# A change to a kernel

A Trainium2 kernel in raw Bass. Each change is traced through the code before it is run; then its result is given, and at the end why.

## The inputs

From the reference program:

~~~python
kernel_name = 'mk_recurrent_d2_jaxref_r8_8e54d6'
~~~

The reference program's inputs, by name, type and shape:

~~~text
L0_attn_x: float32 [4, 512, 128]
L0_attn_w_q: float32 [128, 128]
L0_attn_b_q: float32 [128]
L0_attn_w_k: float32 [128, 128]
L0_attn_b_k: float32 [128]
L0_attn_w_v: float32 [128, 32]
L0_attn_b_v: float32 [32]
L0_attn_rms_q_w: float32 [8]
L0_attn_rms_k_w: float32 [8]
L0_attn_w_o: float32 [128, 128]
L0_attn_b_o: float32 [128]
L0_ffn_gate_w: float32 [128, 8]
L0_ffn_gate_b: float32 [8]
L0_ffn_w1: float32 [8, 128, 512]
L0_ffn_b1: float32 [8, 512]
L0_ffn_w2: float32 [8, 512, 128]
L0_ffn_b2: float32 [8, 128]
L1_attn_ln1_g: float32 [128]
L1_attn_ln1_b: float32 [128]
L1_attn_wq: float32 [128, 128]
L1_attn_bq: float32 [128]
L1_attn_wk: float32 [128, 128]
L1_attn_bk: float32 [128]
L1_attn_wv: float32 [128, 128]
L1_attn_bv: float32 [128]
L1_attn_wproj: float32 [128, 128]
L1_attn_bproj: float32 [128]
L1_attn_ln2_g: float32 [128]
L1_attn_ln2_b: float32 [128]
L1_attn_w1: float32 [128, 512]
L1_attn_b1: float32 [512]
L1_attn_w2: float32 [512, 128]
L1_attn_b2: float32 [128]
L1_ffn_gate_w: float32 [8, 128]
L1_ffn_gate_b: float32 [8]
L1_ffn_expert_bias: float32 [8]
L1_ffn_w1: float32 [8, 128, 512]
L1_ffn_b1: float32 [8, 512]
L1_ffn_w2: float32 [8, 512, 128]
L1_ffn_b2: float32 [8, 128]
~~~

## The kernel

This version passes the check below. Parts that the changes do not touch are left out, as marked.

~~~python
from contextlib import ExitStack
import concourse.bass as bass
import numpy as np
from concourse import mybir
F32 = mybir.dt.float32
BF16 = mybir.dt.bfloat16
ALU = mybir.AluOpType
ACT = mybir.ActivationFunctionType
AX = mybir.AxisListType
P = 128
D = 128
B, T = 4, 512
NT = T // P
NTT = B * NT
H, HD = 16, 8
NU = T // 64
# ... lines 17 to 24 stand in the diff
SPLIT = 6 * HD
BIG = 1e10
LN_EPS = 1e-5
RMS_EPS = 1.1920929e-07
BLOBS = {
    "first": (("ident", P), ("L0_wqk", 2 * P), ("sel", 64), ("L0_gw", NE), ("L0_bqk", 2), ("L0_rms", 2)),
    "second": (("iota8", NTT * NE), ("cnst", 2 * P + NTT + NXT + NE + NE * NE), ("L0_gb", NE), ("L0_wv", 32), ("L0_bv", 32),
               ("L0_wo", D), ("L0_bo", D), ("tab", 12)),
    "third": (("L1_wqk", 2 * P), ("L1_wv", D), ("L1_wo", D), ("L1_bo", D), ("L1_gw", NE), ("L1_gb", NE), ("L1_eb", NE),
              ("L1_mw1", DF), ("L1_mw2", DF), ("L1_mb2", D), ("L1_bqk", 2), ("L1_bv", 1), ("L1_mb1", FC), ("L1_ln", 4)),
# ... lines 35 to 41 left out
GROUP_AT = [at(1, 4), at(1, 6), at(1, 8), at(1, 10), at(2, 1), at(2, 3), at(2, 5), at(2, 7), at(2, 9), at(3, 0), at(3, 2), at(3, 4),
            at(7, 2), at(7, 4), at(7, 6), at(7, 8), at(7, 10), at(8, 1), at(8, 3), at(8, 5), at(8, 7), at(8, 9), at(9, 0), at(9, 2)]
GROUP = {s: g for g, s in enumerate(GROUP_AT)}
# ... lines 45 to 47 left out
JOIN = {s: c for c, s in enumerate(JOIN_AT)}
PROJECT_AT = [at(4, 5), at(5, 1), at(6, 0), at(7, 0)]
ROUTE_AT = at(6, 6)
class Steps:
    def __init__(self, eng, sem):
        self.eng, self.sem, self.n = eng, sem, 0
    def __call__(self, ins):
        self.n += 1
        ins.then_inc(self.sem, 1)
        self.eng.wait_ge(self.sem, self.n)
# ... lines 58 to 60 left out
    def meet(self):
        self.eng.wait_ge(self.sem, self.n)
class Bank:
    def __init__(self):
        self.held = None
    def take(self, eng, freed_by, count):
        if self.held is not None:
            eng.wait_ge(*self.held)
        self.held = (freed_by, count)
def flat(t):
    return t[:, :, :].rearrange("p n e -> p (n e)")
def block_kernel(nc, a, out, dbg):
    with ExitStack() as ctx:
        def sb(name, shape, dt=F32):
            return ctx.enter_context(nc.sbuf_tensor(name, shape, dt))
        def sem(name):
            return ctx.enter_context(nc.semaphore(name))
        ps_score = ctx.enter_context(nc.psum_tensor("ps_score", [P, 2, 1024], F32))
        ps_turn = ctx.enter_context(nc.psum_tensor("ps_turn", [P, 2, 512], F32))
        ps_proj = ctx.enter_context(nc.psum_tensor("ps_proj", [P, 2, 512], F32))
        SLOT = [ps_score[:, n, :] for n in range(2)]
        EX, ED, CT, M = ps_turn[:, 0, :], ps_turn[:, 1, :], ps_proj[:, 0, :], ps_proj[:, 1, :]
        blob = {}
        W = {}
        for name, fields in BLOBS.items():
            dt = BF16 if name in ("masks", "edges") else F32
            blob[name] = sb(name, [P, sum(n for _, n in fields)], dt)
            lo = 0
            for field, n in fields:
                W[field] = blob[name][:, lo:lo + n]
                lo += n
# ... lines 92 to 100 left out
        tile_no = W["cnst"][:, P + NTT:P + NTT + NXT]
        tile_before = W["cnst"][:, P + NTT + NXT:2 * P + NTT + NXT]
        tile_sum = W["cnst"][:, 2 * P + NTT + NXT:2 * P + NTT + NXT + NE]
# ... lines 104 to 112 left out
        moe = sb("moe", [P, NTT * D])
# ... lines 114 to 174 left out
        wblock = sb("wblock", [P, WS, WB])
        w1, b1s = wblock[:, :, 0:DF], wblock[:, :, DF:DF + FC]
        w2, b2r = wblock[:, :, DF + FC:2 * DF + FC], wblock[:, :, 2 * DF + FC:WB]
        hT = xn[:, 0:2 * T].rearrange("p (n k) -> p n k", n=2)
        xg = sb("xg", [P, WS, D])
        xgT = sb("xgT", [P, 2, P])
        ys = sb("ys", [P, 4, D])
# ... lines 182 to 190 left out
        reached = left[:, 2 * P:2 * P + NXT * NE].rearrange("p (j e) -> p j e", e=NE)
        expertf = sb("expertf", [P, NXT])
        expert = sb("expert", [P, NXT], mybir.dt.int32)
        sorted_x = nc.dram_tensor("sorted_x", (NXT * P, D), F32, kind="Internal").ap()
        sorted_y = nc.dram_tensor("sorted_y", (NXT * P, D), F32, kind="Internal").ap()
# ... lines 196 to 207 left out
        hidden = q2raw[:, :].rearrange("p (c n) -> p c n", c=FC)
# ... lines 209 to 211 left out
        for p in PERIODS:
            for k in range(STEPS):
# ... lines 214 to 219 left out
                if 0 <= p - 7 < B and k in (6, 7):
                    UNITS.append(("up", 1, p - 7, k - 6))
        PLACE = {unit: n % 2 for n, unit in enumerate(UNITS)}
# ... lines 223 to 227 left out
        made = sem("constants_made")
        filled = sem("filled")
# ... lines 230 to 250 left out
        stored = sem("stored")
        def pack(eng, dst, parts, terms, done, n, loaded):
            for s in range(3):
                eng.wait_ge(done, n + s + 1)
                for m, part in enumerate(terms):
                    if part == s:
                        for par in range(2):
                            r = 64 * par + HD * m
                            eng.dma_start(dst[r:r + HD, :, :], parts[64 * par:64 * par + 64, s, :]).then_inc(loaded, 16)
# ... lines 260 to 264 left out
            nc.vector.tensor_copy(parts[:, 1, :], left_).then_inc(done, 1)
            dv.wait_ge(done, n + 2)
            nc.vector.tensor_tensor(parts[:, 2, :], left_, parts[:, 1, :], ALU.subtract).then_inc(done, 1)
# ... lines 268 to 348 stand in the diff
            qe, ke = sem("a0_q_kept"), sem("a0_k_kept")
            vp, v = sem("a0_v_projected"), sem("a0_v_kept")
            ss, mean = sem("a0_squares_summed"), sem("a0_mean_square")
# ... lines 352 to 358 left out
            sc1, th, sum, mx = sem("a0_scores"), sem("a0_tanh"), sem("a0_tanh_summed"), sem("a0_max")
# ... lines 360 to 379 left out
        class Mlp:
            var, rstd, h = sem("m_var"), sem("m_rstd"), sem("m_h")
            tr, hT, up, act = sem("m_turned"), sem("m_turned_kept"), sem("m_up"), sem("m_hidden")
# ... lines 383 to 393 left out
        def halves(m, w):
            lo = 64 * m + 32 * w
            return ((0, lo, 64),) if lo + 64 <= T else ((0, lo, 32), (32, 0, 32))
        def tensor_program(te):
            misc, exb, edb = Bank(), Bank(), Bank()
            slots = [Bank() for n in range(2)]
            def turn_norm(L, c):
                n = B * L + c
                te.wait_ge((n_xn, n_xr)[L], NT * (c + 1))
                edb.take(te, n_xT, n + 1)
                src = (xn[:, c * T:(c + 1) * T], xraw)[L]
                for t in range(NT):
                    ins = te.transpose(ED[:, t * P:(t + 1) * P], src[:, t * D:(t + 1) * D], ident)
                ins.then_inc(n_tr, 1)
            def gates(L, c):
                te.wait_ge(n_xT, B * L + c + 1)
                if L == 1 and c == 0:
                    exb.take(te, n_gate, 2)
                for t in range(NT):
                    o = (CT, EX)[L][:, (c * NT + t) * NE:(c * NT + t + 1) * NE]
                    ins = te.matmul(o, (xnT, xrT)[L][:, (c * NT + t) * P:(c * NT + t + 1) * P], W[f"L{L}_gw"], start=True, stop=True)
                ins.then_inc(n_gp, 1)
            def count_routes(L):
                te.wait_ge(r_pick, L + 1)
                edb.take(te, r_pos, L + 1)
                one = flat(pick8b)
                te.matmul(ED[:, 0:P], one, ones[:, :], start=True, stop=True).then_inc(r_tot, 1)
            def count_earlier(L):
                one = flat(pick8b)
                te.wait_ge(r_totk, L + 1)
                te.matmul(ED[:, P:2 * P], earlier, one, start=True, stop=False)
                te.matmul(ED[:, P:2 * P], totals, tile_before, start=False, stop=True)
                te.matmul(ED[:, 2 * P:2 * P + NE], totals, tile_sum, start=True, stop=True).then_inc(r_cnt, 1)
            def project0(b, z):
                if b == 0 and z == 0:
                    te.wait_ge(n_xT, 1)
                if b == 0 and z == 1:
                    exb.take(te, f.ke, 1)
                    bank = EX
                else:
                    misc.take(te, (f.qe, f.ke)[z], b + 1)
                    bank = M
# ... lines 436 to 463 left out
            def scores0(b, n):
# ... lines 465 to 472 left out
                bank = [SLOT[place][:, 512 * par:512 * par + 512] for par in range(2)]
# ... lines 474 to 492 left out
            def inverse_sum(b):
                te.wait_ge(f.inv, b + 1)
                misc.take(te, f.sinv, b + 1)
                te.matmul(M[:, 0:NT * H], ones[:, :], inv[:, :, :].rearrange("p t h -> p (t h)"), start=True, stop=True).then_inc(f.tot, 1)
            def turn_fitness(b):
                te.wait_ge(f.fit, 2 * b + 2)
                misc.take(te, f.fTs, b + 1)
                te.transpose(M[:, 0:P], fitshift[:, :], ident).then_inc(f.fT, 1)
# ... lines 501 to 506 left out
            def logits0(b, u):
# ... lines 508 to 513 left out
                bank = [SLOT[place][:, 512 * par:512 * par + 512] for par in range(2)]
# ... lines 515 to 573 left out
            def out_bias():
                te.wait_ge(g1.folded, 1)
                misc.take(te, g1.bo, 1)
                te.matmul(M[:, 0:D], fold[:, 2:3].broadcast_to([P, P]), W["L1_wo"], start=True, stop=True).then_inc(g1.fold, 1)
# ... lines 578 to 584 left out
            def values1(b, c):
                misc.take(te, g1.v, 4 * b + 2 * c + 2)
                for m in range(4):
                    lo = b * T + 64 * (4 * c + m)
# ... lines 589 to 596 left out
            def scores1(b, m):
# ... lines 598 to 604 left out
                bank = [SLOT[place][:, 512 * par:512 * par + 512] for par in range(2)]
# ... lines 606 to 625 left out
            def logits1(b, m):
# ... lines 627 to 632 left out
                bank = [SLOT[place][:, 512 * par:512 * par + 512] for par in range(2)]
# ... lines 634 to 663 left out
            def mlp_turn(c):
                te.wait_ge(m1.h, NT * (c + 1))
                misc.take(te, m1.hT, c + 1)
# ... lines 667 to 669 left out
            def mlp_up(c, half):
                place = PLACE["up", 1, c, half]
                te.wait_ge(m1.hT, c + 1)
                slots[place].take(te, m1.act, FC * c + 2 * half + 2)
                for n in range(2):
                    ch = 2 * half + n
                    te.matmul(SLOT[place][:, n * T:(n + 1) * T], W["L1_mw1"][:, ch * P:(ch + 1) * P], hxT[:, :],
                              start=True, stop=True).then_inc(m1.up, 1)
            def mlp_down(c):
                te.wait_ge(m1.act, FC * (c + 1))
                misc.take(te, m1.out, c + 1)
                if c == B - 1:
                    exb.take(te, m1.out, c + 1)
                for t in range(NT):
                    o = (EX if c == B - 1 and t >= 2 else M)[:, t * D:(t + 1) * D]
                    for ch in range(FC):
                        ins = te.matmul(o, hidden[:, ch, t * P:(t + 1) * P],
                                        W["L1_mw2"][:, ch * D:(ch + 1) * D], start=(ch == 0), stop=(ch == FC - 1))
                    if t % 2 == 1:
                        ins.then_inc(m1.dn, 1)
            te.wait_ge(in_["first"], 16)
# ... lines 691 to 707 left out
            for p in PERIODS:
                b0, b1, c = p - 1, p - 5, p - 7
                for k in range(STEPS):
# ... lines 711 to 723 left out
                    if 0 <= b0 - 2 < B and k < 2:
                        project_out(f, 0, b0 - 2, 2 + k)
                    if 0 <= b1 - 1 < B and u == 6:
# ... lines 727 to 743 stand in the diff
                        scores1(b1, k)
                    if k == 0:
                        if 0 <= b0 - 2 < B:
# ... lines 747 to 767 left out
                    if s == ROUTE_AT + 2:
                        count_earlier(1)
                    if 0 <= b1 < B and k in (2, 4):
# ... lines 771 to 776 stand in the diff
                        if k in (6, 7):
                            mlp_up(c, k - 6)
                        if k == 9:
# ... lines 780 to 797 left out
        def scalar_program(ac):
            def keep_turned(L, c):
                n = B * L + c
                ac.wait_ge(n_tr, n + 1)
                nc.scalar.activation((xnT, xrT)[L][:, c * T:(c + 1) * T], ED, ACT.Copy).then_inc(n_xT, 1)
            def keep_in0(b, z):
                ac.wait_ge((f.qp, f.kp)[z], b + 1)
                if b == 0 and z == 0:
                    ac.wait_ge(in_["first"], 16)
# ... lines 807 to 810 left out
                bank = EX if b == 0 and z == 1 else M
                nc.scalar.activation((q32, k32)[z][:, :], bank, ACT.Identity, bias=W["L0_bqk"][:, z:z + 1])
                nc.scalar.activation((sqq, sqk)[z][:, :], bank, ACT.Square, bias=W["L0_bqk"][:, z:z + 1]).then_inc((f.qe, f.ke)[z], 1)
# ... lines 814 to 816 left out
            def tanh(b, n):
                i = NU * b + n
                ac.wait_ge(f.sc1, i + 1)
                if i >= 2:
                    ac.wait_ge(f.sum, i - 1)
# ... lines 822 to 830 left out
            def keep_context(s, b, t):
# ... lines 832 to 837 left out
                nc.scalar.activation(ctxT[:, :], CT, ACT.Copy).then_inc(s.ctx, 1)
            def keep_head(s, b, n):
# ... lines 840 to 845 left out
                nc.scalar.activation(headT[:, :], M[:, 0:P], ACT.Copy).then_inc(s.hTs, 1)
# ... lines 847 to 855 left out
            def keep_values1(b, c):
# ... lines 857 to 862 left out
                for w in range(2):
                    r = slice(64 * w, 64 * w + 64)
                    nc.scalar.activation(v[r, b % 2, 4 * c:4 * c + 4, :].rearrange("p m (h e) -> p m h e", e=18)[:, :, :, 9 * w:9 * w + 8],
                                         M[r, :].rearrange("p (m h e) -> p m h e", m=4, e=HD), ACT.Copy).then_inc(g1.v, 1)
            def join_tanh(L, c):
# ... lines 868 to 870 left out
                nc.scalar.activation(tj if L == 0 else xrT[:, c * T:(c + 1) * T], moe[:, c * T:(c + 1) * T], ACT.Tanh, scale=(1.0, 0.5)[L]).then_inc(j_e, 1)
            def mlp_keep_turned(c):
                ac.wait_ge(m1.tr, c + 1)
                nc.scalar.activation(hxT[:, :], M, ACT.Copy).then_inc(m1.hT, 1)
            def mlp_hidden(c, half):
                if c >= 1 and half == 0:
                    ac.wait_ge(m1.dn, 2 * c)
                for n in range(2):
                    ch = 2 * half + n
                    ac.wait_ge(m1.up, FC * c + ch + 1)
                    nc.scalar.activation(hidden[:, ch, :], SLOT[PLACE["up", 1, c, half]][:, n * T:(n + 1) * T], ACT.Gelu,
# ... lines 882 to 889 left out
            for p in PERIODS:
                b0, b1, c = p - 1, p - 5, p - 7
                for k in range(STEPS):
                    s, u = at(p, k), k - 3
                    if 0 <= b0 - 1 < B and u >= 0:
                        exp(f, 0, b0 - 1, u)
                    if 0 <= b1 - 1 < B and u >= 0:
# ... lines 897 to 904 stand in the diff
                        if k < 2:
                            keep_in0(b0 + 1, k)
# ... lines 907 to 931 left out
                            keep_context(g1, b1 - 1, u // 2 - 1)
                    if 0 <= b0 - 2 < B and k == 0:
# ... lines 934 to 940 stand in the diff
                            join_tanh(1, n)
                    if k == STEPS - 1:
# ... lines 943 to 946 left out
        def vector_program(dv):
            st = Steps(dv, dve_chain)
            def norm_stats(L, c):
# ... lines 950 to 958 left out
                if L == 0:
                    nc.vector.tensor_scalar(var[:, c, 0, :], v_, LN_EPS, None, ALU.add).then_inc(n_var, 1)
                else:
                    st(nc.vector.tensor_scalar(var[:, c, 0, :], v_, LN_EPS, None, ALU.add))
                    st(nc.vector.reciprocal(lnt[:, :], var[:, c, 0, :]))
                    st(nc.vector.tensor_tensor(lnt[:, :], lnt[:, :], v_, ALU.mult))
                    nc.vector.tensor_scalar(var[:, c, 1, :], lnt[:, :], LN_EPS, None, ALU.add).then_inc(n_var, 1)
# ... lines 966 to 983 left out
            def first_best(dst, src):
                st(nc.vector.tensor_reduce(best[:, :], src, AX.X, ALU.max))
                st(nc.vector.tensor_tensor(pick8[:, :, :], src, best[:, :, None].broadcast_to([P, NTT, NE]), ALU.is_equal))
                st(nc.vector.tensor_tensor(pick8[:, :, :], pick8[:, :, :], iota8, ALU.mult))
                st(nc.vector.tensor_reduce(dst[:, :], pick8[:, :, :], AX.X, ALU.min))
            def onehot(src):
                return nc.vector.tensor_tensor(pick8b[:, :, :], iota8, src[:, :, None].broadcast_to([P, NTT, NE]), ALU.is_equal)
            def keep_gates(L):
                dv.wait_ge(n_gp, B * (L + 1))
                bank = (CT, EX)[L][:, 0:P].rearrange("p (t e) -> p t e", e=NE)
                if L == 0:
                    dv.wait_ge(in_["second"], 16)
                    nc.vector.tensor_tensor(gate[:, :, :], bank, W["L0_gb"][:, None, :].broadcast_to([P, NTT, NE]), ALU.add).then_inc(n_gate, 1)
                    dv.wait_ge(n_gate, 1)
                else:
                    nc.vector.tensor_tensor(gate[:, :, :], bank, unscale[:, :, None].broadcast_to([P, NTT, NE]), ALU.mult).then_inc(n_gate, 1)
                    dv.wait_ge(n_gate, 2)
                    st(nc.vector.tensor_tensor(gate[:, :, :], gate[:, :, :], gbe[:, None, :].broadcast_to([P, NTT, NE]), ALU.add))
            def pick_expert(L):
                first_best(pickA, gate[:, :, :])
                if L == 0:
                    st(onehot(pickA))
                    st(nc.vector.scalar_tensor_tensor(out=pick8b[:, :, :], in0=pick8b[:, :, :], scalar=-3e38, in1=gate[:, :, :],
                                                      op0=ALU.mult, op1=ALU.add))
# ... lines 1008 to 1010 left out
            def keep_totals(L):
                dv.wait_ge(r_tot, L + 1)
                nc.vector.tensor_copy(totals, ED[:, 0:P]).then_inc(r_totk, 1)
            def positions(L):
# ... lines 1015 to 1017 left out
                st(nc.vector.tensor_tensor(tiles16[:, :, :], ED[:, 2 * P:2 * P + NE, None].broadcast_to([P, NE, NTT]),
# ... lines 1019 to 1027 left out
            def tile_experts():
# ... lines 1029 to 1032 left out
                nc.vector.tensor_scalar(expert[:, :], expertf[:, :], float(NE - 1), None, ALU.min).then_inc(r_exp, 1)
            def join(L, c):
                y, s_, x_, t_ = (z[:, c * T:(c + 1) * T] for z in (moe, s_out, x, xrT))
                dv.wait_ge(j_e, B * L + c + 1)
                if L == 0:
# ... lines 1038 to 1040 left out
                    nc.vector.tensor_tensor(x_, x_, y, ALU.add).then_inc(j_x, 1)
# ... lines 1042 to 1051 left out
            def last_out():
                for h in range(2):
                    lo = (B - 1) * T + h * 2 * D
# ... lines 1055 to 1057 left out
                    nc.vector.tensor_tensor(x[:, lo:lo + 2 * D], x[:, lo:lo + 2 * D], s_out[:, lo:lo + 2 * D], ALU.add).then_inc(j_x, 1)
            def mean_square(b):
# ... lines 1060 to 1062 left out
                nc.vector.tensor_scalar(mean, M[:, 0:P], 1.0 / HD, RMS_EPS, ALU.mult, ALU.add).then_inc(f.mean, 1)
# ... lines 1064 to 1079 left out
            def reduce0(b, n):
# ... lines 1081 to 1085 left out
                nc.vector.tensor_reduce(tsum[:, t, :].rearrange("p (a r) -> p a r", a=2)[:, :, 4 * hf:4 * hf + 4],
                                        th[:, n % 2, :].rearrange("p (a j k) -> p a j k", a=2, k=P),
                                        AX.X, ALU.add).then_inc(f.sum, 1)
            def keep_values0(b):
# ... lines 1090 to 1094 left out
                nc.vector.tensor_tensor(v0[b % 2].rearrange("p u (g e) -> p u g e", e=32)[:, :, :, 0:8],
                                        M[:, 0:256].rearrange("p (u g e) -> p u g e", g=4, e=8),
                                        W["L0_bv"].rearrange("p (g e) -> p g e", e=8)[:, None, :, :].broadcast_to([P, NU, 4, 8]),
                                        ALU.add).then_inc(f.v, 1)
            def inverse(b):
                dv.wait_ge(f.sum, NU * b + NU)
# ... lines 1101 to 1103 left out
            def fitness(b):
                dv.wait_ge(f.tot, b + 1)
                nc.vector.tensor_reduce(sinv[:, :], M[:, 0:NT * H].rearrange("p (t h) -> p h t", h=H), AX.X, ALU.add).then_inc(f.sinv, 1)
                dv.wait_ge(f.sinv, b + 1)
                st(nc.vector.reciprocal(sinv[:, :], sinv[:, :]))
                f_ = fitshift[:, 0:64].rearrange("p (h t) -> p t h", t=NT)
                nc.vector.tensor_tensor(f_, inv[:, :, :], sinv[:, None, :].broadcast_to([P, NT, H]), ALU.mult).then_inc(f.fit, 1)
                dv.wait_ge(f.fit, 2 * b + 1)
                nc.vector.scalar_tensor_tensor(out=fitshift[:, 64:128].rearrange("p (h t) -> p t h", t=NT), in0=gmx[b % 2], scalar=-1.0,
                                               in1=f_, op0=ALU.mult, op1=ALU.mult).then_inc(f.fit, 1)
            def turned_fitness(b):
                dv.wait_ge(f.fT, b + 1)
                nc.vector.tensor_copy(fitT[:, :], M[:, 0:P]).then_inc(f.fTs, 1)
                if b >= 1:
                    dv.wait_ge(f.q2ld, 288 * b)
                dv.wait_ge(f.fTs, b + 1)
                split(dv, st, sh3[64:128], fitT[64:128, :], f.shpart, 3 * b)
            def fit_q(b):
                dv.wait_ge(f.spread, b + 1)
                if b == 0:
                    dv.wait_ge(r_sorted, 16 * NTT)
                nc.vector.tensor_tensor(q2f[:, :], qn[b % 2], M, ALU.mult).then_inc(f.q2, 1)
                dv.wait_ge(f.q2, b + 1)
                split(dv, st, parts2, q2f[:, :], f.q2part, 3 * b)
# ... lines 1128 to 1137 left out
            def keep_out0(b, t):
                n = NT * b + t
                dv.wait_ge(f.op, n + 1)
                nc.vector.tensor_tensor(s_out[:, n * D:(n + 1) * D], M[:, P:2 * P], W["L0_bo"], ALU.add).then_inc(f.o, 1)
# ... lines 1142 to 1149 left out
            def keep_out_bias():
                dv.wait_ge(g1.fold, 2)
                nc.vector.tensor_tensor(bout[:, :], M[:, 0:D], W["L1_bo"], ALU.add).then_inc(g1.bo, 1)
# ... lines 1153 to 1175 left out
            def blend(b, t):
# ... lines 1177 to 1181 left out
                st(nc.vector.tensor_tensor(w_, w_, tab_w[:, t, None, :].broadcast_to([P, H, 2]), ALU.mult))
                if b >= 1 and t == 0:
                    dv.wait_ge(g1.ht, NT * b)
                nc.vector.tensor_tensor(blended[:, t, :, :].rearrange("p a (h e) -> p h a e", e=HD), o[:, :, :, 0:8],
                                        w_[:, :, :, None].broadcast_to([P, H, 2, 8]), ALU.mult).then_inc(g1.bl, 1)
            def keep_out1(b, n):
# ... lines 1188 to 1191 left out
                nc.vector.tensor_tensor(s_out[:, i * D:(i + 1) * D], s_out[:, i * D:(i + 1) * D], M[:, P:2 * P], ALU.add).then_inc(g1.o, 1)
                dv.wait_ge(g1.o, NT * b + n + 1)
                st(nc.vector.bn_stats(mstats[:, TILES[n], :], s_out[:, i * D:(i + 1) * D]))
            def mlp_stats(c):
# ... lines 1196 to 1198 left out
                nc.vector.tensor_scalar(mvar[:, :], mmv[:, :, 1], LN_EPS, None, ALU.add).then_inc(m1.var, 1)
# ... lines 1200 to 1207 left out
            def mlp_out(c):
                dv.wait_ge(m1.dn, 2 * c + 2)
                dv.wait_ge(m1.b2, c + 1)
                nc.vector.tensor_tensor(s_out[:, c * T:(c + 1) * T], s_out[:, c * T:(c + 1) * T], M, ALU.add).then_inc(m1.out, 1)
            dv.wait_ge(made, 3)
# ... lines 1213 to 1217 left out
            dv.wait_ge(in_["first"], 16)
# ... lines 1219 to 1234 left out
            for p in PERIODS:
                b0, b1, c = p - 1, p - 5, p - 7
                for k in range(STEPS):
                    s, u = at(p, k), k - 3
                    if s - 1 in GROUP:
                        ex.vec_bias(dv, GROUP[s - 1])
                    if 0 <= b0 - 1 < B and u in (3, 5, 7):
# ... lines 1242 to 1247 stand in the diff
                        if k == 4:
                            rms_inverse(b0 + 1)
                        if k in (5, 6):
                            normalise(b0 + 1, k - 5)
                    if 0 <= b0 < B and k == 4:
                        keep_values0(b0)
                    for n in range(B):
                        if s - PROJECT_AT[n] in (1, 2):
# ... lines 1256 to 1266 stand in the diff
                        keep_out0(b0 - 1, u // 2 - 2)
                    if 0 <= b0 - 2 < B and k < 2:
                        keep_out0(b0 - 2, 2 + k)
                    if 0 <= b1 - 1 < B and u == 6:
# ... lines 1271 to 1278 stand in the diff
                        blend(b1 - 2, 3)
                    if 0 <= b0 < B and k < NU:
                        reduce0(b0, k)
# ... lines 1282 to 1308 left out
        def gpsimd_program(po):
            def root_norm(L, c):
                po.wait_ge(n_var, B * L + c + 1)
# ... lines 1312 to 1316 left out
            def scatter(L):
                po.wait_ge(n_xn, NTT * (L + 1))
                po.wait_ge(r_pos, L + 1)
                for t in range(NTT):
                    po.indirect_dma_start(out=sorted_x, out_offset=bass.IndirectOffsetOnAxis(ap=pos[:, t:t + 1], axis=0),
# ... lines 1322 to 1328 stand in the diff
            def residual(c):
                po.wait_ge(g1.bo, 1)
                po.wait_ge(j_x, c + 1)
                po.wait_ge(n_xn, NTT + NT * (c + 1))
                s4 = s_out[:, c * T:(c + 1) * T].rearrange("p (t d) -> p t d", d=D)
                x4 = xn[:, c * T:(c + 1) * T].rearrange("p (t d) -> p t d", d=D)
                nc.gpsimd.tensor_tensor(s4, x4, bout[:, None, :].broadcast_to([P, NT, D]), ALU.add).then_inc(g1.res, 1)
            def clear_values(z):
                if z == 0:
                    po.wait_ge(f.sc2, NU * 3)
                else:
                    po.wait_ge(f.pv, NU * B)
                po.memset(v[:, z, :, :], 0.0).then_inc(v_clear, 1)
                po.wait_ge(v_clear, 3 * z + 1)
                for w in range(2):
                    ins = po.memset(v[64 * w:64 * w + 64, z, :, :].rearrange("p u (h e) -> p u h e", e=18)[:, :, :, 9 * w + 8], 1.0)
                    ins.then_inc(v_clear, 1)
                po.wait_ge(v_clear, 3 * z + 3)
                po.sem_inc(g1.clear, 1)
            def mlp_root(c):
                po.wait_ge(m1.var, c + 1)
                nc.gpsimd.tensor_tensor(mrstd[:, :], mvar[:, :], neghalf[:, 0:NT], ALU.pow).then_inc(m1.rstd, 1)
            def mlp_bias(c):
                po.wait_ge(m1.h, NT * (c + 1))
                s4 = s_out[:, c * T:(c + 1) * T].rearrange("p (t d) -> p t d", d=D)
# ... lines 1354 to 1360 stand in the diff
            for n in range(2):
                po.memset(v0[n].rearrange("p u (g e) -> p u g e", e=32)[:, :, :, 8], 1.0).then_inc(v0_made, 1)
# ... lines 1363 to 1371 stand in the diff
            po.wait_ge(g1.folded, 1)
            ln = W["L1_ln"]
            for w_, z in ((W["L1_wqk"], 0), (W["L1_wv"], 0), (W["L1_mw1"], 2)):
                nc.gpsimd.tensor_scalar(w_, w_, ln[:, z:z + 1], None, ALU.mult).then_inc(g1.scaled, 1)
            for p in PERIODS:
                c = p - 7
                for k in range(STEPS):
                    s = at(p, k)
# ... lines 1380 to 1387 stand in the diff
                        root_norm(1, JOIN[s])
                        residual(JOIN[s])
# ... lines 1390 to 1399 left out
        def sync_program(sp):
# ... lines 1401 to 1424 left out
            def pack1(b, z):
                if b >= 1:
                    sp.wait_ge((g1.qld, g1.kld)[z], 192 * b)
                free = ((f.sc1, 24), (f.sc1, 32), (f.vp, 4), (g1.sc2, NU)) if z == 0 else \
                    ((f.sc2, 16), (f.sum, 32), (f.sc2, 32), (g1.sc2, NU))
# ... lines 1430 to 1443 left out
            load_blob("first")
# ... lines 1445 to 1457 left out
            for p in PERIODS:
                b0, b1, c = p - 1, p - 5, p - 7
                for k in range(STEPS):
# ... lines 1461 to 1466 left out
                        for par in range(2):
                            sp.dma_start(shp[64 * par + 6:64 * par + 7, :, :], a["one_row"].bitcast(BF16)).then_inc(g1.row, 16)
# ... lines 1469 to 1483 stand in the diff
                        ex.load_rows(sp, g + 2)
                    if 1 <= b0 + 1 < B and k in (6, 7):
# ... lines 1486 to 1490 left out
            for n in range(B - 1):
                sp.wait_ge(j_x, B + n + 1)
                sp.dma_start(out3[:, n * NT:(n + 1) * NT, :],
                             x[:, n * T:(n + 1) * T].rearrange("p (n d) -> p n d", d=D)).then_inc(stored, 16)
            for h in range(2):
                lo = (B - 1) * NT + 2 * h
# ... lines 1497 to 1503 stand in the diff
        @block.vector
        def _(dv):
# ... lines 1506 to 1510 left out
        def _(po):
            gpsimd_program(po)
# ... lines 1513 to 1517 left out
def shape_constants():
# ... lines 1519 to 1523 left out
    c["iota8"] = np.broadcast_to(np.arange(NE, dtype=np.float32) - 100, (P, NTT, NE)).copy()
# ... lines 1525 to 1546 left out
    for t in range(NT):
        tab[:, t] = (~pair(causal, t)).sum(1)
# ... lines 1549 to 1565 left out
    c["cnst"] = np.concatenate([np.triu(np.ones((P, P)), 1), np.tile(128.0 * np.arange(NTT), (P, 1)),
                                np.tile(1.0 * np.arange(NXT), (P, 1)),
# ... lines 1568 to 1571 left out
def laid_out(inp):
# ... lines 1573 to 1575 left out
    def rows(vec):
        return np.broadcast_to(vec[None, :], (P, vec.shape[0]))
    a["x"] = np.roll(g["L0_attn_x"], ROT, axis=1)
    for L, q, k, v, o in ((0, "w_q", "w_k", "w_v", "w_o"), (1, "wq", "wk", "wv", "wproj")):
# ... lines 1580 to 1613 left out
~~~

## The check

Each version is built for the chip and then run in the instruction-level simulator with its race detector on. The run must end, and the outputs must be finite and agree with the reference within bounds. A version can fail by a data race, a semaphore race, a deadlock, NaN or inf, wrong values, a read of memory that it has not written, or a refusal by the build. The simulator fills memory that was never written with NaN and refuses most reads of bytes that still belong to an earlier tile.

## Change 1, to the kernel above

~~~diff
--- before.py
+++ after.py
@@ -17,8 +17,8 @@
 NE, DF = 8, 512
 FC = DF // P
 WB = 2 * DF + FC + D
-NXT = NTT + NE
-NG = NXT // 2
+NXT = NTT + NE - 1
+NG = (NXT + 1) // 2
 WIN = 64
 WS = 4
 ROT = 16
@@ -268,81 +268,98 @@
         Q_TERMS, K_TERMS = (0, 0, 0, 1, 1, 2), (0, 1, 2, 0, 1, 0)
         class Experts:
             def __init__(self):
+                self.first = [sem(f"x_first_weights_in{n}") for n in range(2)]
                 self.rows_in = [sem(f"x_rows_in_ring{n}") for n in range(2)]
                 self.loaded = [sem(f"x_weights_in_ring{n}") for n in range(2)]
                 self.turned, self.kept = sem("x_turned"), sem("x_turned_kept")
                 self.up, self.biased, self.hidden = sem("x_up"), sem("x_biased"), sem("x_hidden")
-                self.down, self.y, self.y_biased = sem("x_down"), sem("x_y"), sem("x_y_biased")
-                self.stored = sem("x_stored")
+                self.down, self.y = sem("x_down"), sem("x_y")
+                self.relu = sem("x_relu")
+                self.stored = [sem(f"x_stored_ring{n}") for n in range(2)]
+            def tiles(self, g):
+                return 2 if 2 * (g % NG) + 1 < NXT else 1
+            def ups(self, g):
+                return NXT * (g // NG) + 2 * (g % NG)
+            def bank_read(self, tile):
+                return (self.biased, tile) if tile <= NXT else (self.relu, FC * (tile - NXT))
+            def weights_in(self, g):
+                if g % NG < 2:
+                    return self.first[g % 2], 32 * (g // NG + 1)
+                return self.loaded[g % 2], 16 * sum(self.tiles(m) for m in range(g % 2, g + 1, 2) if m % NG >= 2)
             def load_rows(self, sp, g):
-                i = g % NG
-                sp.dma_start(xg[:, 2 * (g % 2):2 * (g % 2) + 2, :],
-                             sorted_x[2 * i * P:2 * (i + 1) * P, :].rearrange("(n p) d -> p n d", p=P)).then_inc(self.rows_in[g % 2], 16)
-            def load_weights(self, sp, g):
+                i, n = g % NG, self.tiles(g)
+                lo = 2 * (g % 2)
+                sp.dma_start(xg[:, lo:lo + n, :],
+                             sorted_x[2 * i * P:(2 * i + n) * P, :].rearrange("(n p) d -> p n d", p=P)).then_inc(self.rows_in[g % 2], 16)
+            def load_weights(self, eng, g):
                 L, i = g // NG, g % NG
-                for n in range(2):
+                for n in range(self.tiles(g)):
                     j, k = 2 * i + n, 2 * (g % 2) + n
-                    e = sp.value_load(expert[0:1, j:j + 1], min_val=0, max_val=NE - 1)
-                    sp.dma_start(wblock[:, k, :], a[f"L{L}_we"][bass.ds(e * P, P), :]).then_inc(self.loaded[g % 2], 16)
+                    e = eng.value_load(expert[0:1, j:j + 1], min_val=0, max_val=NE - 1)
+                    eng.dma_start(wblock[:, k, :], a[f"L{L}_we"][bass.ds(e * P, P), :]).then_inc(self.weights_in(g)[0], 16)
             def store(self, sp, g):
-                i = g % NG
-                sp.wait_ge(self.y_biased, g + 1)
-                sp.dma_start(sorted_y[2 * i * P:2 * (i + 1) * P, :].rearrange("(n p) d -> p n d", p=P),
-                             ys[:, 2 * (g % 2):2 * (g % 2) + 2, :]).then_inc(self.stored, 16)
+                i, n = g % NG, self.tiles(g)
+                lo = 2 * (g % 2)
+                sp.wait_ge(self.y, g + 1)
+                sp.dma_start(sorted_y[2 * i * P:(2 * i + n) * P, :].rearrange("(n p) d -> p n d", p=P),
+                             ys[:, lo:lo + n, :]).then_inc(self.stored[g % 2], 16)
             def pe_turn(self, te, g, turn_bank):
                 te.wait_ge(self.rows_in[g % 2], 16 * (g // 2 + 1))
                 turn_bank.take(te, self.kept, g + 1)
-                for n in range(2):
+                for n in range(self.tiles(g)):
                     ins = te.transpose(ED[:, n * P:(n + 1) * P], xg[:, 2 * (g % 2) + n, :], ident)
                 ins.then_inc(self.turned, 1)
             def pe_up(self, te, g, up_bank, turn_bank):
                 te.wait_ge(self.kept, g + 1)
-                te.wait_ge(self.loaded[g % 2], 32 * (g // 2 + 1))
-                for n, (bank, used) in enumerate(((EX, up_bank), (ED, turn_bank))):
-                    used.take(te, self.biased, 2 * g + n + 1)
+                te.wait_ge(*self.weights_in(g))
+                for n in range(self.tiles(g)):
+                    bank, used = ((ED, turn_bank), (EX, up_bank))[n]
+                    used.take(te, *self.bank_read(self.ups(g) + n + 1))
                     for c in range(FC):
                         ins = te.matmul(bank[:, c * P:(c + 1) * P], w1[:, 2 * (g % 2) + n, c * P:(c + 1) * P], xgT[:, n, :],
                                         start=True, stop=True)
                     ins.then_inc(self.up, 1)
-            def pe_down(self, te, g, turn_bank, beside_turn):
-                te.wait_ge(self.hidden, g + 1)
-                if beside_turn:
-                    turn_bank.held = (self.y, g + 1)
+            def pe_down(self, te, g, up_bank):
+                if g < NG:
+                    te.wait_ge(self.hidden, g + 1)
                 else:
-                    turn_bank.take(te, self.y, g + 1)
-                for n in range(2):
+                    te.wait_ge(self.relu, FC * (self.ups(g) - NXT + self.tiles(g)))
+                up_bank.take(te, self.y, g + 1)
+                for n in range(self.tiles(g)):
                     for c in range(FC):
-                        ins = te.matmul(ED[:, (2 + n) * P:(3 + n) * P], hT[:, n, c * P:(c + 1) * P],
+                        ins = te.matmul(EX[:, n * P:(n + 1) * P], hT[:, n, c * P:(c + 1) * P],
                                         w2[:, 2 * (g % 2) + n, c * D:(c + 1) * D], start=(c == 0), stop=(c == FC - 1))
                 ins.then_inc(self.down, 1)
             def act_turn(self, ac, g):
                 ac.wait_ge(self.turned, g + 1)
                 if g >= 1:
-                    ac.wait_ge(self.up, 2 * g)
-                    ac.wait_ge(self.down, g)
-                nc.scalar.activation(xgT[:, :, :].rearrange("p n k -> p (n k)"), ED[:, 0:2 * P], ACT.Copy).then_inc(self.kept, 1)
+                    ac.wait_ge(self.up, self.ups(g))
+                m = self.tiles(g) * P
+                nc.scalar.activation(xgT[:, :, :].rearrange("p n k -> p (n k)")[:, 0:m], ED[:, 0:m], ACT.Copy).then_inc(self.kept, 1)
             def act_hidden(self, ac, g):
-                ac.wait_ge(self.biased, 2 * g + 2)
-                h_ = hT[:, :, :].rearrange("p n k -> p (n k)")
-                nc.scalar.activation(h_, h_, ACT.Gelu if g < NG else ACT.Relu).then_inc(self.hidden, 1)
-            def act_out(self, ac, g):
-                ac.wait_ge(self.down, g + 1)
-                if g >= 2:
-                    ac.wait_ge(self.stored, 16 * (g - 1))
-                nc.scalar.activation(ys[:, 2 * (g % 2):2 * (g % 2) + 2, :].rearrange("p n k -> p (n k)"),
-                                     ED[:, 2 * P:4 * P], ACT.Copy).then_inc(self.y, 1)
+                ac.wait_ge(self.biased, self.ups(g) + self.tiles(g))
+                h_ = hT[:, :, :].rearrange("p n k -> p (n k)")[:, 0:self.tiles(g) * FC * P]
+                nc.scalar.activation(h_, h_, ACT.Gelu).then_inc(self.hidden, 1)
             def vec_bias(self, dv, g):
-                for n, bank in enumerate((EX, ED)):
-                    dv.wait_ge(self.up, 2 * g + n + 1)
+                for n in range(self.tiles(g)):
+                    dv.wait_ge(self.up, self.ups(g) + n + 1)
                     if n == 0 and g >= 1:
                         dv.wait_ge(self.down, g)
-                    nc.vector.tensor_tensor(hT[:, n, :].rearrange("p (c k) -> p c k", c=FC), bank.rearrange("p (c k) -> p c k", c=FC),
-                                            b1s[:, 2 * (g % 2) + n, :, None].broadcast_to([P, FC, P]), ALU.add).then_inc(self.biased, 1)
-            def pool_bias(self, po, g):
-                po.wait_ge(self.y, g + 1)
-                po.wait_ge(self.loaded[g % 2], 32 * (g // 2 + 1))
-                at_ = slice(2 * (g % 2), 2 * (g % 2) + 2)
-                nc.gpsimd.tensor_tensor(ys[:, at_, :], ys[:, at_, :], b2r[:, at_, :], ALU.add).then_inc(self.y_biased, 1)
+                    bank = (ED, EX)[n]
+                    if g < NG:
+                        nc.vector.tensor_tensor(hT[:, n, :].rearrange("p (c k) -> p c k", c=FC), bank.rearrange("p (c k) -> p c k", c=FC),
+                                                b1s[:, 2 * (g % 2) + n, :, None].broadcast_to([P, FC, P]), ALU.add).then_inc(self.biased, 1)
+                    else:
+                        for c in range(FC):
+                            nc.vector.tensor_scalar(hT[:, n, c * P:(c + 1) * P], bank[:, c * P:(c + 1) * P],
+                                                    b1s[:, 2 * (g % 2) + n, c:c + 1], 0.0, ALU.add, ALU.max).then_inc(self.relu, 1)
+            def vec_out(self, dv, g):
+                dv.wait_ge(self.down, g + 1)
+                if g >= 2:
+                    dv.wait_ge(self.stored[g % 2], 16 * (g // 2))
+                lo, n = 2 * (g % 2), self.tiles(g)
+                nc.vector.tensor_tensor(ys[:, lo:lo + n, :], EX[:, 0:n * P].rearrange("p (n k) -> p n k", n=n),
+                                        b2r[:, lo:lo + n, :], ALU.add).then_inc(self.y, 1)
         ex = Experts()
         class First:
             qp, kp = sem("a0_q_projected"), sem("a0_k_projected")
@@ -727,17 +744,14 @@
                         project_out(g1, 1, b1 - 1, 0)
                     if 0 <= b1 - 2 < B and k < 3:
                         project_out(g1, 1, b1 - 2, 1 + k)
-                    if 0 <= b0 < B:
-                        if k == 8:
-                            inverse_sum(b0)
-                        if k == 9:
-                            turn_fitness(b0)
+                    if 0 <= b0 < B and k == 9:
+                        turn_fitness(b0)
                     if 0 <= b1 < B and k == 8:
                         turn_max(b1)
                     if s in GROUP:
                         ex.pe_turn(te, GROUP[s], edb)
                     if s - 2 in GROUP:
-                        ex.pe_down(te, GROUP[s - 2], edb, s in GROUP)
+                        ex.pe_down(te, GROUP[s - 2], exb)
                     if 0 <= b0 < B and k < NU:
                         scores0(b0, k)
                     if 0 <= b1 < B and k < NU:
@@ -771,6 +785,8 @@
                         values1(b1, k // 2 - 1)
                     if s in GROUP:
                         ex.pe_up(te, GROUP[s], exb, edb)
+                    if 0 <= b0 < B and k == 8:
+                        inverse_sum(b0)
                     if 0 <= c < B:
                         if k == 5:
                             mlp_turn(c)
@@ -897,8 +913,6 @@
                         exp(g1, 1, b1 - 1, u)
                     if s in GROUP:
                         ex.act_turn(ac, GROUP[s])
-                    if s - 2 in GROUP:
-                        ex.act_out(ac, GROUP[s - 2])
                     if 0 <= b0 < B and k < NU:
                         tanh(b0, k)
                     if 1 <= b0 + 1 < B:
@@ -934,7 +948,7 @@
                         keep_head(f, b0 - 2, 3)
                     if 0 <= b1 - 2 < B and k in (0, 1):
                         keep_head(g1, b1 - 2, 2 + k)
-                    if s - 1 in GROUP:
+                    if s - 1 in GROUP and GROUP[s - 1] < NG:
                         ex.act_hidden(ac, GROUP[s - 1])
                     if s == at(10, 0):
                         for n in range(B):
@@ -1242,6 +1256,8 @@
                         normalise_head(b0 - 1, u // 2 - 1)
                     if 0 <= b1 - 1 < B and u in (3, 5, 7):
                         blend(b1 - 1, u // 2 - 1)
+                    if s - 2 in GROUP:
+                        ex.vec_out(dv, GROUP[s - 2])
                     if 1 <= b0 + 1 < B:
                         if k == 3:
                             mean_square(b0 + 1)
@@ -1256,11 +1272,8 @@
                             split_in(n, s - PROJECT_AT[n] - 1)
                     if 0 <= c < B - 1 and k == 10:
                         mlp_out(c)
-                    if 0 <= b0 < B:
-                        if k == 8:
-                            fitness(b0)
-                        if k == 10:
-                            fit_q(b0)
+                    if 0 <= b0 < B and k == 10:
+                        fit_q(b0)
                     if 0 <= b1 < B and k == 8:
                         shift_parts(b1)
                     if 0 <= b0 - 1 < B and u in (4, 6):
@@ -1271,8 +1284,11 @@
                         keep_out1(b1 - 1, 0)
                     if 0 <= b1 - 2 < B and k < 3:
                         keep_out1(b1 - 2, 1 + k)
-                    if 0 <= b0 < B and k == 9:
-                        turned_fitness(b0)
+                    if 0 <= b0 < B:
+                        if k == 8:
+                            fitness(b0)
+                        if k == 9:
+                            turned_fitness(b0)
                     if 0 <= b0 - 2 < B and k == 0:
                         normalise_head(b0 - 2, 3)
                     if 0 <= b1 - 2 < B and k == 0:
@@ -1322,7 +1338,8 @@
                                           in_=xn[:, t * D:(t + 1) * D], in_offset=None).then_inc(r_sorted, 16)
             def gather(L, c):
                 if c == 0:
-                    po.wait_ge(ex.stored, 16 * NG * (L + 1))
+                    for n in range(2):
+                        po.wait_ge(ex.stored[n], 16 * NG // 2 * (L + 1))
                 for t in range(c * NT, (c + 1) * NT):
                     po.indirect_dma_start(out=moe[:, t * D:(t + 1) * D], out_offset=None, in_=sorted_y,
                                           in_offset=bass.IndirectOffsetOnAxis(ap=pos[:, t:t + 1], axis=0)).then_inc(back[c], 16)
@@ -1354,7 +1371,7 @@
                 nc.gpsimd.tensor_tensor(s4, s4, W["L1_mb2"][:, None, :].broadcast_to([P, NT, D]), ALU.add).then_inc(m1.b2, 1)
             po.memset(neghalf[:, :], -0.5).then_inc(made, 1)
             po.memset(ones[:, :], 1.0).then_inc(made, 1)
-            po.memset(moe[:, 0:NXT // 2 * D], 0.0).then_inc(made, 1)
+            po.memset(moe[:, 0:NG * D], 0.0).then_inc(made, 1)
             for n in range(2):
                 po.memset(v0[n], 0.0).then_inc(v0_made, 1)
             po.wait_ge(v0_made, 2)
@@ -1363,9 +1380,9 @@
             po.wait_ge(made, 3)
             for c in range(B):
                 root_norm(0, c)
-            for h in range(2):
-                po.dma_start(sorted_x[h * (NXT // 2) * P:(h + 1) * (NXT // 2) * P, :].rearrange("(n p) d -> p n d", p=P),
-                             moe[:, 0:NXT // 2 * D].rearrange("p (n d) -> p n d", d=D)).then_inc(filled, 16)
+            for lo, n in ((0, NG), (NG, NXT - NG)):
+                po.dma_start(sorted_x[lo * P:(lo + n) * P, :].rearrange("(n p) d -> p n d", p=P),
+                             moe[:, 0:n * D].rearrange("p (n d) -> p n d", d=D)).then_inc(filled, 16)
             pack(po, K0[0], kh, K_TERMS, f.kpart, 0, f.kld0)
             po.wait_ge(filled, 32)
             scatter(0)
@@ -1380,8 +1397,9 @@
                     if 0 <= c < B and k == 3:
                         mlp_root(c)
                         mlp_bias(c)
-                    if s - 2 in GROUP:
-                        ex.pool_bias(po, GROUP[s - 2])
+                    if s - 2 in GROUP and GROUP[s - 2] % NG + 2 < NG:
+                        po.wait_ge(ex.y, GROUP[s - 2] + 1)
+                        ex.load_weights(po, GROUP[s - 2] + 2)
                     if s - 3 == GROUP_AT[NG - 1]:
                         gather(0, 0)
                     if s in JOIN:
@@ -1469,15 +1487,13 @@
                     if s in FIRST_LOADS:
                         L = FIRST_LOADS[s]
                         sp.wait_ge(r_exp, L + 1)
+                        for g in (NG * L, NG * L + 1):
+                            ex.load_weights(sp, g)
                         sp.wait_ge(r_sorted, 16 * NTT * (L + 1))
                         for g in (NG * L, NG * L + 1):
                             ex.load_rows(sp, g)
-                            ex.load_weights(sp, g)
-                    if s - 3 in GROUP:
-                        g = GROUP[s - 3]
-                        ex.store(sp, g)
-                        if g % NG + 2 < NG:
-                            ex.load_weights(sp, g + 2)
+                    if s - 2 in GROUP:
+                        ex.store(sp, GROUP[s - 2])
                     if s - 1 in GROUP and GROUP[s - 1] % NG + 2 < NG:
                         g = GROUP[s - 1]
                         sp.wait_ge(ex.turned, g + 1)
@@ -1497,7 +1513,8 @@
                 sp.wait_ge(j_x, 2 * B + h)
                 sp.dma_start(out3[:, lo:lo + 2, :], x[:, lo * D:(lo + 2) * D].rearrange("p (n d) -> p n d", d=D)).then_inc(stored, 16)
             sp.wait_ge(stored, 16 * (B + 1))
-            sp.wait_ge(ex.stored, 32 * NG)
+            for n in range(2):
+                sp.wait_ge(ex.stored[n], 16 * NG)
         @block.sync
         def _(sp):
             sync_program(sp)
~~~

### Trace

1. Hunks in order.
- Constants: `NXT = NTT + NE - 1`, `NG = (NXT + 1) // 2`; widths of `cnst`, `reached`, `expertf`, `expert`, `sorted_x`, `sorted_y` follow.
- `Experts`: new semaphores `first[2]`, `relu`, `stored[2]`; `y_biased` gone. Up tile 0 goes to ED and tile 1 to EX; down goes to EX. `act_out` and `pool_bias` become `vec_out`; layer 1 gets bias plus relu on the vector engine.
- Tensor program: `inverse_sum` (bank M) moves after `pe_up`; `pe_down` takes `exb`.
- Scalar program: `act_out` gone; `act_hidden` only for g < NG.
- Vector program: `vec_out` added at s-2; `fitness` moves down within step 8.
- Pool: `gather` waits both store rings; `moe` fill widths; weights for g+2 loaded from the Pool queue.
- Sync: first weights before the `r_sorted` wait; `store` at s-2; final wait on both rings.

2. Sizes. NXT = 23, NG = 12. `GROUP_AT` has 24 entries, which is 2·NG. Are 23 tiles enough? 2048 tokens go to 8 experts; padding is at most 8·127 = 1016 rows, under 1024, so the tiles number at most 23. `tiles(11)`: 2·11+1 = 23 is not below 23, so 1. `ups(11)` = 22, `ups(12)` = 23, `ups(23)` = 45. `load_rows(11)` reads rows 22·128 to 23·128, the last of `sorted_x`. Closed.

3. Fill. `moe[:, 0:NG * D]` is 1536 columns. The two DMAs cover tiles 0–11 and 12–22, reading 12·D and 11·D columns; `filled` reaches 32. Every row of `sorted_x` is written. The `cnst` slices sum P+NTT+NXT, then P, then NE, within the declared width; `np.arange(NXT)` shrinks with it.

4. Weight counts. `first[0]` gets two DMAs for g=0 (32) and two for g=12 (64); the waits are 32 and 64. `loaded[1]`: g=3 waits 32, g=11 waits 16·(2+2+2+2+1) = 144, g=15 waits 176. Can a later load fill an earlier wait? Load g+2 is issued after `po.wait_ge(ex.y, GROUP[s - 2] + 1)`; `y` follows `down`, which follows `pe_up` of g, which already passed its wait. Sync increments only `first` and Pool only `loaded`. The Trainium skill warns that DMAs sharing a semaphore in flight give meaningful results only at the full count; both tiles' total is what is awaited. Closed.

5. Weight slots. Load g+2 overwrites slot pair g%2. Its readers are w1 (up), b1s (bias), w2 (down) and b2r (`vec_out`). `y` >= g+1 covers all four. For g=12 and 13, Sync waits only `r_exp` >= 2 before writing. Are groups 10 and 11 finished? Layer-1 routing follows the joins, which follow `gather`, which waits `stored[n]` >= 96; `store` waits `y`. So yes.

6. `expert` on the Pool queue. `value_load` for g=2 has no `r_exp` wait of its own. It waits `y` >= 1, which needs `first[0]` >= 32, whose DMAs Sync issued after `sp.wait_ge(r_exp, L + 1)`. For g=14 it waits `y` >= 13, which passes through `r_exp` >= 2. The rewrite of `expert` for layer 1 comes after all layer-0 groups, and each Pool load precedes its own weight DMA, whose completion those groups consumed. Closed.

7. Bank ED. `pe_turn` g takes ED, held as (kept, g+1); `pe_up` tile 0 waits that, then holds it as `bank_read(ups+1)`. The next `pe_turn` waits for the vector read. For g=12, tile 24 gives (`relu`, 4); for g=11, tile 23 gives (`biased`, 23). `vec_bias` increments `relu` four times per tile, so tile 46 gives 92 = 4·23. The dropped `ac.wait_ge(self.down, g)` guarded a down product in ED; down is in EX now. `xgT` reuse is guarded by `up` >= `ups(g)`.

8. Bank EX. Step s of group g: `pe_down(g-1)` takes EX, waiting tile 1's bias read; it holds (y, g). `pe_up(g)` tile 1 waits `y` >= g. `vec_out(g-1)` sits early in the vector step s, and its `down` is issued before `pe_up(g)`. For g=11 only ED is used for up, and `pe_down(11)` waits (y, 11). The pair (y, 12) is then met by `gates(1, 0)`. PE writes and vector reads never overlap.

9. `hT`. `vec_bias` g writes after `down` >= g. Layer 0: `act_hidden` waits `biased` at `ups+tiles`, 23 at g=11, and covers 512 columns there, exactly those written. Layer 1: `pe_down(12)` waits `relu` >= 8; `pe_down(23)` waits 4·(45-23+1) = 92. `hidden` stops at 12 and only g < NG waits on it. `hT` aliases `xn`, which scatter reads; rows are still loaded after `r_sorted`, so bias comes after the scatter.

10. `ys` and stores. `vec_out(2)` waits `stored[0]` >= 16, `vec_out(12)` >= 96, `vec_out(23)` waits `stored[1]` >= 176. Each ring gets six stores per layer: `16 * NG // 2 * (L + 1)` is 96 and 192, and the end waits 192. All are full totals. Slot 3 is unused for g=11.

11. Operand legality. `vec_out` reads one PSUM input and one SBUF input into SBUF on the vector engine; the skill's PSUM page allows one PSUM tensor input. The relu instruction has one PSUM input, a [P,1] fp32 scalar and an immediate, which is legal. The Pool weight DMA is a plain fp32 copy with a register offset in DRAM, 128 rows of 4624 bytes.

12. Does moving `inverse_sum` deadlock? b0 is valid for p 1–4 and b1 for p 5–8, so `turn_max` and `shift_parts` never share its step. At (1,8) `inverse_sum` follows `pe_up(2)`, which needs `y` >= 2 and `loaded[0]` >= 32. `vec_out(1)` precedes `fitness(0)` on the vector queue; the load is issued after `y` >= 1 at (1,6). Tile 0 of group 2 needs `kept` 3 from the scalar engine, independent of `fitness`. At step 9 `turn_fitness` waits `fit`, already reached by then.

13. M bank at step 8 for p >= 2: a head turn of b0-1 may now stand before `inverse_sum`. `normalise_head` is still ahead of `fitness`, and the visible `keep_head` increments `s.hTs` on the scalar engine. If that turn held M until `keep_out0` at step 9, `fitness` would block it. The `take` lines of the head turn are left out, so this stays open and unproved.

14. Other waits. `store` at s-2 waits only `y`. Pool's old `pool_bias` also waited `y` at this place, so its blocking point is unchanged. The visible code has no remaining user of `y_biased`. Semaphores grow by three; the total cannot be formed.

15. Forecast. No printed line gives a fault. The riskiest new access is `pe_down` into EX next to `vec_bias` and `vec_out`, closed by `up_bank.take(te, self.y, g + 1)`. The remaining risk is the unprinted order on M around `inverse_sum`. The expected outcome is that the version passes.

Verdict before the run: it passes the check (chance of passing: 80 in 100).

### Result

The version deadlocked.

~~~text
DeadlockException: Deadlock detected!
simulate(): machine quiescent with 7 timeline(s) still parked — deadlock:
  Core 0: DVE waits for PE, PE waits for DVE.
  Core 0: DVE is stuck at I-1090 (EventSemaphore, just before kernel.py:361): x_down (Sem149) is 7 and must be >= 8. PE I-4822 (Matmult, kernel.py:330) would add 1, but comes 12 instructions after I-4808, where PE is stuck; 16 more instructions would add to it.
  Core 0: PE is stuck at I-4808 (Matmult, kernel.py:517): a0_out (Sem197) is 1 and must be >= 2. DVE I-1093 (TensorTensor, kernel.py:1155) would add 1, but comes 2 instructions after I-1090, where DVE is stuck; 14 more instructions would add to it.
  Core 0: PL is stuck at I-3292 (TensorLoad, kernel.py:298): x_y (Sem150) is 7 and must be >= 8. DVE I-1091 (TensorTensor, kernel.py:361) would add 1, but comes 1 instruction after I-1090, where DVE is stuck; 16 more instructions would add to it.
  Core 0: SP is stuck at I-270 (DMACopy, kernel.py:304): x_y (Sem150) is 7 and must be >= 8. DVE I-1091 (TensorTensor, kernel.py:361) would add 1, but comes 1 instruction after I-1090, where DVE is stuck; 16 more instructions would add to it.
  Core 0: ACT is stuck at I-2375 (EventSemaphore, just before kernel.py:338): x_turned (Sem144) is 8 and must be >= 9. PE I-4812 (Matmult, kernel.py:310) would add 1, but comes 3 instructions after I-4808, where PE is stuck; 15 more instructions would add to it.
~~~

## Trying a fix

DVE stands in `vec_out(7)` at step (2,9), needing `x_down` 8 and seeing 7. Its `keep_out0(0, 1)`, two instructions later, would raise `a0_out` from 1 to 2. PE stands in the transpose of `turn_fitness(1)` on that `a0_out` >= 2: bank M is likely still held by the projection of tile 1, issued earlier in the step. `pe_down(7)` follows it on PE. Each queue thus needs an instruction behind the other's block. The change set this off by putting `vec_out` on the vector queue ahead of `keep_out0`. PL, SP and ACT only follow. A repair must let `pe_down` pass before PE waits for `keep_out0`. Putting `vec_out` after `keep_out0` would also do, but would delay `y`, which `pe_up` needs, behind vector work whose partners are left out. So `turn_fitness` moves behind `pe_down`.

~~~diff
--- before.py
+++ after.py
@@ -745,6 +745,4 @@
                     if 0 <= b1 - 2 < B and k < 3:
                         project_out(g1, 1, b1 - 2, 1 + k)
-                    if 0 <= b0 < B and k == 9:
-                        turn_fitness(b0)
                     if 0 <= b1 < B and k == 8:
                         turn_max(b1)
@@ -753,4 +751,6 @@
                     if s - 2 in GROUP:
                         ex.pe_down(te, GROUP[s - 2], exb)
+                    if 0 <= b0 < B and k == 9:
+                        turn_fitness(b0)
                     if 0 <= b0 < B and k < NU:
                         scores0(b0, k)
~~~

`pe_down(7)` no longer stands behind the wait for `a0_out`, so `vec_out(7)` completes, `keep_out0(0, 1)` frees M and `turn_fitness(1)` follows before `turned_fitness(1)` needs it. M keeps its order of users, and `pe_turn` and `pe_down` use other banks, so no count changes. The remaining risk is a later step, such as (3,4) or those of layer 1, where left-out tensor work before `pe_down` waits for vector work behind `vec_out`, or a race hidden so far. Chance of passing: 72 in 100.

The patched version passed the check.

The pass confirms that `pe_down(7)` no longer waits behind `turn_fitness(1)`; the patched version was not run on a chip. The patch cures the fault and keeps the whole change. It gives up `turn_fitness(1)` starting ahead of `pe_turn(8)` and `pe_down(7)`; by `GROUP_AT` the order differs at step (2,9) alone. Moving `vec_out` below `keep_out0` is another place to mend at this step, so "A repair must let `pe_down` pass" was too strong. The holder of M rested on left-out lines, as "likely" said.

## Why change 1 failed

The rule comes from the code and the message: a wait blocks everything behind it on its engine's queue, so two queues must not each put a wait for the other ahead of the instruction that the other needs. Before the change `act_out` evacuated the down product on the scalar queue, so no `down` wait stood before `keep_out0` in this DVE step. A chip would hang too: the Trainium skill's PSUM page makes the VectorE queue strict FIFO and has matmuls start in program order.

The trace in hindsight. Step 12 went wrong. It checked `inverse_sum` at p = 1 and closed step 9 with "`turn_fitness` waits `fit`, already reached by then". That ignored the second wait, `misc.take(te, f.fTs, b + 1)`, and p = 2, the first period in which `keep_out0(b0 - 1, ...)` runs.

Step 8 noted that `vec_out` "sits early in the vector step" but checked only that `down` is issued before `pe_up(g)`, not what precedes `pe_down` on PE. Step 13 came near, naming `keep_out0` at step 9, but paired it with `inverse_sum` at step 8.

The printed code was enough. `turn_fitness` precedes `pe_down`, and `vec_out` precedes `keep_out0`. `keep_out0` reads `M[:, P:2 * P]` and stands before `turned_fitness` on DVE. In the passing kernel PE must therefore fill M for it before `turn_fitness`, or that kernel would itself deadlock. The patched version keeps that order on M and changes only where `turn_fitness` stands, now behind `pe_turn` and `pe_down`.

Step 15's forecast falls with this.

To carry over. When a bank's evacuation moves to another engine's queue, list for each coinciding step what precedes the producer on its queue and what follows the new wait on the other. Include every `take` of a shared bank, and try the first period in which work of the previous batch overlaps.
